# A change to a kernel

A Trainium2 kernel in raw Bass. Each change is traced through the code before it is run; then its result is given, and at the end why.

## The inputs

From the reference program:

~~~python
kernel_name = 'mk_flamingo_gated_d1_seqx_r4_b667d5'
~~~

The reference program's inputs, by name, type and shape:

~~~text
x: float32 [4, 512, 256]
ctx_1024: float32 [4, 1601, 256]
itok_BxS_0_511: int32 [4, 512]
g_xattn: float32 [1]
g_ffn: float32 [1]
L0_xattn_Wq: float32 [256, 256]
L0_xattn_Wkv: float32 [512, 256]
L0_xattn_Wo: float32 [256, 256]
L0_ffn_gate_w: float32 [8, 256]
L0_ffn_w1: float32 [8, 256, 1024]
L0_ffn_b1: float32 [8, 1024]
L0_ffn_w2: float32 [8, 1024, 256]
L0_ffn_b2: float32 [8, 256]
~~~

## The kernel

This version passes the check below. Parts that the changes do not touch are left out, as marked.

~~~python
from contextlib import ExitStack
import concourse.bass as bass
from concourse import mybir
P = 128
F32 = mybir.dt.float32
F16 = mybir.dt.float16
BF16 = mybir.dt.bfloat16
I32 = mybir.dt.int32
U8 = mybir.dt.uint8
U32 = mybir.dt.uint32
ALU = mybir.AluOpType
ACT = mybir.ActivationFunctionType
AX_X = mybir.AxisListType.X
HEADS, WIN, TOP_K = 16, 4, 2
EPS = 1e-5
MASKED = -3.0e38
X_SCALE, W_SCALE, H_SCALE = 64.0, 64.0, 4.0
W_UNSCALE = 1.0 / (H_SCALE * W_SCALE) / W_SCALE
def flamingo_layer(nc, x, ctx_in, seg, g_xattn, g_ffn, Wq, Wkv, Wo, gate_w, w1, b1, w2, b2, out):
    B, S, D = x.shape
    CTX = ctx_in.shape[1]
    E, _, F = w1.shape
    T = B * S // P
    TPB = S // P
    HD = D // HEADS
    KC = D // P
    FC = F // P
    NT = T * TOP_K + E - 1
    N_TOK = B * S
    CHUNKS = CTX // P
    UNITS = 4 * E
    UC = KC * F // 2
    assert TPB == 4 and KC == 2 and FC == 8 and T == 16 and UNITS == 2 * T and D == 256
    xd = nc.dram_tensor("tokens_split", (N_TOK + P, 2 * D), F16).ap()
    acc = nc.dram_tensor("rows_sum", (N_TOK + P, D), F32).ap()
    kvd = nc.dram_tensor("keys_values", (B * CTX, 2 * D), F32).ap()
# ... lines 37 to 46 left out
    with ExitStack() as ctx:
        def sb(name, shape, dt):
            return ctx.enter_context(nc.sbuf_tensor(name, shape, dt))
        def sem(name):
            return ctx.enter_context(nc.semaphore(name))
# ... lines 52 to 60 left out
        b1T = sb("b1T", [P, E * FC], F32)
# ... lines 62 to 73 left out
        ident16 = sb("ident16", [P, P], F16)
        before = sb("before", [P, P], F16)
# ... lines 76 to 129 left out
        def over(i, *dims, spare=spare):
            names = " ".join("abc"[:len(dims)])
            n = 1
            for d in dims:
                n *= d
            return spare[:, i:i + n].rearrange(f"p ({names}) -> p {names}", **dict(zip("abc", dims)))
# ... lines 136 to 153 left out
        r_end = sb("r_end", [P, E], F32)
# ... lines 155 to 169 left out
        slot_row = sb("slot_row", [P, NT], I32)
        slot_w = sb("slot_w", [P, NT], F32)
        l_cmp = over(0, NT, E, spare=kv_rest[0])
        l_e = flat_x2T[:, 2 * NT:3 * NT]
        tile_e = sb("tile_e", [P, NT], I32)
        gcol = sb("gcol", [P, 2, 1], I32)
        scol = sb("scol", [P, 2, 1], I32)
        sel0_16 = sel0.bitcast(F16)
        xg = [sel0_16[:, 512 * i:512 * i + 512] for i in range(2)]
        xT = [sel0_16[:, 1024 + 512 * i:1536 + 512 * i].rearrange("p (a c) -> p a c", a=4) for i in range(2)]
        y_sb = [sel0[:, 1024 + 256 * i:1280 + 256 * i] for i in range(2)]
        h32 = [sel1[:, 1024 * i:1024 * i + 1024] for i in range(2)]
        kv16 = kv_words.bitcast(F16)
        h_hi = [kv16[:, 1024 * i:1024 * i + 1024] for i in range(2)]
        h_lo = [kv16[:, 2048 + 1024 * i:3072 + 1024 * i] for i in range(2)]
        ps = ctx.enter_context(nc.psum_tensor("ps", [P, 8, 512], F32))
# ... lines 186 to 192 left out
        ps_x16 = ps[:, 0, :].bitcast(F16)
        ps_h = [ps[:, 1:3, :].rearrange("p a c -> p (a c)"), ps[:, 3:5, :].rearrange("p a c -> p (a c)")]
        ps_y = [ps[:, 5, :], ps[:, 6, :]]
# ... lines 196 to 206 left out
        block = ctx.enter_context(nc.Block())
        def wait(eng, name, value):
            if not isinstance(value, int) or value > 0:
                eng.wait_ge(s[name], value)
        def wait_apart(eng, name, value):
            wait(eng, name, value)
            if not isinstance(value, int):
                eng.sem_inc(s["unused"], 1)
        def half_count(t, parity):
            return 8 * (t - parity) + 16
        def attention_steps(eng, step, lead, lag):
            def fixed(t):
                step(t, t % 4, lambda d: 0 <= t + d < T)
            for t in range(-lead, 4):
                fixed(t)
            with eng.Fori(1, 3) as b:
                for k in range(4):
                    step(b * 4 + k, k, lambda d: True)
            for t in range(12, T + lag):
                fixed(t)
        def expert_steps(eng, step, lead, lag):
            def fixed(q):
                step(q, q % 2, lambda d: 0 <= q + d < NT)
            for q in range(-lead, 4):
                fixed(q)
            with eng.Fori(2, (NT - 4) // 2) as i:
                for k in range(2):
                    step(i * 2 + k, k, lambda d: True)
            for q in range((NT - 4) // 2 * 2, NT + lag):
                fixed(q)
        def at(v):
            return slice(v, v + 1) if isinstance(v, int) else bass.ds(v, 1)
        def tile_of(ap, v):
            return ap[:, at(v), :].rearrange("p o c -> p (o c)")
        def spread_mid(ap, n):
            return ap.rearrange("p (o c) -> p o c", o=1).to_broadcast([P, n, ap.shape[1]])
        def raw(u):
            return w_parts[:, at(u + 2), :, :].rearrange("p o a c -> p (o a c)").bitcast(F32)
        def part_of(u, a):
            return w_parts[:, at(u), a, :].rearrange("p o c -> p (o c)")
        def flag(eng):
            eng.wait_ge(s["seg_flag"], 1)
            return eng.value_load(general_i[0:1, 0:1], min_val=0, max_val=1)
        @block.sync
        def _(sp):
            sp.dma_start(segr_i[:, :], seg_tiles).then_inc(s["seg_in"], 16)
            sp.dma_start(seg_i, seg_row.to_broadcast([P, N_TOK])).then_inc(s["seg_in"], 16)
            sp.dma_start(wq_raw, Wq.rearrange("(o p) c -> p o c", p=P)).then_inc(s["wraw_in"], 16)
            sp.dma_start(wkv_raw, Wkv.rearrange("(o p) c -> p o c", p=P)).then_inc(s["wraw_in"], 16)
            sp.dma_start(wo_raw, Wo.rearrange("(o p) c -> p o c", p=P)).then_inc(s["wraw_in"], 16)
            sp.dma_start(ctx0, ctx_first).then_inc(s["ctx_in"], 16)
            sp.wait_ge(s["consts"], 6)
            sp.dma_start(xd[N_TOK:N_TOK + P, :], zeros[:, :]).then_inc(s["zero_out"], 16)
            sp.dma_start(acc[N_TOK:N_TOK + P, :], zeros.bitcast(F32)).then_inc(s["zero_out"], 16)
            def chunk(n, row):
                sp.dma_start(ctx_g, ctx_rows[bass.ds(row, P), :]).then_inc(s["g_ctx"], 16)
                sp.wait_ge(s["g_kv"], n + 1)
                sp.dma_start(kvd[bass.ds(row, P), :], kv_g).then_inc(s["g_stored"], 16)
                wait_apart(sp, "g_stored", n * 16 + 16)
            def weights_in(t, k):
                e = t // 2 if isinstance(t, int) else (t - k) // 2 + k // 2
                if k % 2 == 0:
                    src = w1_v[at(e), :, :, :].rearrange("o p k f -> p (o k) f")
                    shape = dict(k=KC)
                else:
                    src = w2_v[at(e), :, :, :].rearrange("o p c n -> p (o c) n")
                    shape = dict(k=FC)
                places = slice(2 * t + 2, 2 * t + 4) if isinstance(t, int) else bass.ds(t * 2 + 2, 2)
                dst = w_parts[:, places, :, :].rearrange("p u a c -> p (u a c)").bitcast(F32)\
                    .rearrange("p (k n) -> p k n", **shape)
                sp.dma_start(dst, src).then_inc(s[f"w_in{k}"], 16)
            for b in range(B):
                sp.wait_ge(s[f"x_in{b}"], 16)
            for t in range(4):
                weights_in(t, t)
            general = flag(sp)
            with sp.If(general > 0):
                sp.wait_ge(s["kv_done"], B)
                with sp.Fori(0, B) as b:
                    with sp.Fori(0, CHUNKS) as c:
                        chunk(b * (CHUNKS + 1) + c, b * CTX + c * P)
                    chunk(b * (CHUNKS + 1) + CHUNKS, b * CTX + (CTX - P))
            sp.wait_ge(s["seg_cast"], 1)
            def step(t, k, live):
                if live(4):
                    wait_apart(sp, f"w_in{k}", (t - k) * 4 + 16)
                    weights_in(t + 4, k)
                if live(-2):
                    wait_apart(sp, "xsplit_ok", t - 1)
                    sp.dma_start(xd_v[at(t - 2), :, :].rearrange("o p d -> p (o d)"),
                                 xsplit[:, k % 2, :]).then_inc(s[f"xd_out{k % 2}"], 16)
            attention_steps(sp, step, 0, 2)
            for b in range(B):
                sp.wait_ge(s["acc_ok"], TPB * (b + 1))
                sp.dma_start(acc_v[:, TPB * b:TPB * b + TPB, :],
                             xs[:, TPB * b:TPB * b + TPB, :]).then_inc(s["acc_out"], 16)
            sp.wait_ge(s["scattered"], 16 * NT)
            sp.dma_start(out_rows, acc[0:N_TOK, :]).then_inc(s["out_done"], 16)
            sp.wait_ge(s["out_done"], 16)
            for n in range(2):
                sp.wait_ge(s[f"xd_out{n}"], 16 * T // 2)
            sp.wait_ge(s["zero_out"], 32)
        @block.gpsimd
        def _(pool):
# ... lines 311 to 329 left out
            pool.wait_ge(s["aggr1"], T)
            pool.tensor_scalar(rstd1[:, :], mv1[:, :, 1], EPS, None, ALU.add).then_inc(s["var1"], 1)
            pool.wait_ge(s["var1"], 1)
            pool.tensor_tensor(rstd1[:, :], rstd1[:, :], half[:, :], ALU.pow).then_inc(s["rstd1_ok"], 1)
            general = flag(pool)
            def step(t, k, live):
                if live(1):
                    with pool.If(general > 0):
                        pool.wait_ge(s["g_stored"], 16 * B * (CHUNKS + 1))
                        pool.wait_ge(s["setup"], 1)
                        wait(pool, "aT_ps", t)
                        for j in range(WIN):
                            pool.tensor_copy(win_col[:, j, :], win_i[:, at(t + 1), j]).then_inc(s["g_col"], 1)
                        wait_apart(pool, "g_col", t * WIN + 2 * WIN)
                        for j in range(WIN):
                            pool.indirect_dma_start(sel[:, (k + 1) % 2, j, :], None, kvd,
                                                    bass.IndirectOffsetOnAxis(win_col[:, j, :], 0))\
                                .then_inc(s["g_rows"], 16)
                        pool.wait_ge(s["g_rows"], t * 16 * WIN + 32 * WIN)
                        for j in range(WIN):
                            pool.sem_inc(s["sel_ok"], 1)
                if live(-2):
                    pool.wait_ge(s["x2hi_ok"], t - 1)
                    n = k % 2
                    pool.tensor_tensor(xsplit[:, n, D:2 * D], x2[:, :], xsplit[:, n, 0:D], ALU.subtract)\
                        .then_inc(s["xsplit_ok"], 1)
                if live(0):
                    pool.wait_ge(s["prob_ok"], t + 1)
                    v = sel[:, k % 2, :, D:2 * D].rearrange("p j (h d) -> p j h d", d=HD)
                    pr = prob[:, k % 2, :, :].rearrange("p j (h o) -> p j h o", o=1).to_broadcast([P, WIN, HEADS, HD])
                    pool.tensor_tensor(v, v, pr, ALU.mult).then_inc(s["v_ok"], 1)
                if live(-1):
                    n = (k + 1) % 2
                    wait_apart(pool, "aggr2", t)
                    pool.tensor_scalar(var2[:, :], mv2[:, n, 1:2], EPS, X_SCALE ** -2, ALU.add, ALU.mult).then_inc(s["var2_ok"], 1)
                    pool.wait_ge(s["var2_ok"], t)
                    pool.tensor_tensor(rstd2[:, n, :], var2[:, :], half[:, 0:1], ALU.pow)\
                        .then_inc(s["rstd2_ok"], 1)
                if live(0):
                    pool.wait_ge(s["w_scaled"], t + 1)
                    pool.tensor_tensor(part_of(t * 2 + 1, 1), raw(t * 2 + 1), part_of(t * 2 + 1, 0), ALU.subtract)\
                        .then_inc(s["w_lo_ok1"], 1)
            attention_steps(pool, step, 1, 2)
            def add_b2(t):
                pool.wait_ge(s["b2_rows_ok"], t + 1)
                pool.tensor_tensor(xs[:, t, :], b2_rows[t % 4], xs[:, t, :], ALU.add).then_inc(s["acc_ok"], 1)
            for t in range(T):
                add_b2(t)
            for n in range(2):
                pool.wait_ge(s[f"xd_out{n}"], 16 * T // 2)
            pool.wait_ge(s["zero_out"], 32)
            pool.wait_ge(s["rt"], RT_LIST)
            def moe(q, k, live):
                if live(3):
                    n = (k + 1) % 2
                    wait(pool, f"gathered{n}", half_count(q + 1, n))
                    pool.tensor_copy(gcol[:, n, :], slot_row[:, at(q + 3)]).then_inc(s["gcol_ok"], 1)
                    wait(pool, "gcol_ok", q + 4)
                    wait_apart(pool, "xT_ps", q + 2)
                    pool.indirect_dma_start(xg[n], None, xd, bass.IndirectOffsetOnAxis(gcol[:, n, :], 0))\
                        .then_inc(s[f"gathered{n}"], 16)
                if live(-1):
                    n = (k + 1) % 2
                    if isinstance(q, int) and q == 1:
                        pool.wait_ge(s["acc_out"], 16 * B)
                    wait(pool, "scattered", q * 16 - 16)
                    pool.tensor_copy(scol[:, n, :], slot_row[:, at(q - 1)]).then_inc(s["scol_ok"], 1)
                    wait(pool, "scol_ok", q)
                    wait_apart(pool, "y_ok", q)
                    pool.indirect_dma_start(acc, bass.IndirectOffsetOnAxis(scol[:, n, :], 0), y_sb[n], None,
                                            compute_op=ALU.add).then_inc(s["scattered"], 16)
            expert_steps(pool, moe, 3, 1)
            pool.wait_ge(s["scattered"], 16 * NT)
        @block.scalar
        def _(act):
            act.dma_start(gates[:, 0:1], g_xattn.rearrange("(o n) -> o n", o=1).to_broadcast([P, 1]))\
# ... lines 406 to 419 left out
            act.activation(gateT[:, :, :].rearrange("p k c -> p (k c)"), ps_a[:, 0:KC * E], ACT.Copy)\
                .then_inc(s["small_T"], 1)
            act.activation(b1T[:, :], ps_a[:, 64:64 + E * FC], ACT.Copy).then_inc(s["small_T"], 1)
            for b in range(B):
                act.wait_ge(s["ctxT_ps"], b + 1)
# ... lines 425 to 434 left out
            def chunk(n):
                act.wait_ge(s["g_ctxT_ps"], n + 1)
                act.activation(ctxT_g.rearrange("p k c -> p (k c)"), ps_t[:, 0:256], ACT.Copy).then_inc(s["g_ctxT"], 1)
                act.wait_ge(s["g_kv_ps"], n + 1)
                act.activation(kv_g, ps_sel[:, 0, :], ACT.Copy).then_inc(s["g_kv"], 1)
# ... lines 440 to 442 left out
            def step(t, k, live):
                if live(1):
                    act.wait_ge(s["xnT_ps"], t + 2)
                    wait(act, "q_ps", t + 1)
                    act.activation(xnT[:, :, :].rearrange("p k c -> p (k c)"), ps_t[:, 0:256], ACT.Copy)\
                        .then_inc(s["xnT_ok"], 1)
                if live(-1):
                    act.wait_ge(s["aT_ps"], t)
                    wait(act, "o_ps", t - 1)
                    act.activation(aT[:, :, :].rearrange("p k c -> p (k c)"), ps_a[:, 0:256], ACT.Copy)\
                        .then_inc(s["aT_ok"], 1)
                if live(0):
                    act.wait_ge(s[f"w_in{k}"], (t - k) * 4 + 16)
                    wait_apart(act, "w_lo_ok0", t)
                    act.activation(part_of(t * 2, 0), raw(t * 2), ACT.Copy, scale=W_SCALE).then_inc(s["w_hi_ok0"], 1)
                if live(-2):
                    act.wait_ge(s["x2T_ps"], t - 1)
                    wait(act, "logit_ps", t - 2)
                    act.activation(x2T[:, :, :].rearrange("p k c -> p (k c)"), ps_t[:, 256:512], ACT.Copy)\
                        .then_inc(s["x2T_ok"], 1)
                if live(0):
                    act.wait_ge(s["shifted"], t + 1)
                    act.activation(prob[:, k % 2, :, :].rearrange("p j h -> p (j h)"),
                                   score[:, k % 2, :, :].rearrange("p j h -> p (j h)"), ACT.Exp,
                                   scale=float(HD) ** -0.5).then_inc(s["exped"], 1)
                if live(1):
                    with act.If(general < 1):
                        wait(act, "aT_ps", t)
                        for j in range(WIN):
                            act.wait_ge(s["sel_ps"], t * WIN + (WIN + j + 1))
                            act.activation(sel[:, (k + 1) % 2, j, :], ps_sel[:, j, :], ACT.Copy)\
                                .then_inc(s["sel_ok"], 1)
                if live(-2):
                    act.wait_ge(s["logit_ps"], t - 1)
                    act.activation(tile_of(logit, t - 2), ps_a[:, 256:256 + E], ACT.Copy, scale=1.0 / X_SCALE)\
                        .then_inc(s["logit_ok"], 1)
                if live(0):
                    act.wait_ge(s[f"w_in{k}"], (t - k) * 4 + 16)
                    wait_apart(act, "w_lo_ok1", t)
                    act.activation(part_of(t * 2 + 1, 0), raw(t * 2 + 1), ACT.Copy, scale=W_SCALE)\
                        .then_inc(s["w_hi_ok1"], 1)
                    wait_apart(act, "w_hi_ok1", t + 1)
                    act.activation(raw(t * 2 + 1), raw(t * 2 + 1), ACT.Copy, scale=W_SCALE)\
                        .then_inc(s["w_scaled"], 1)
            attention_steps(act, step, 1, 2)
            act.wait_ge(s["rt"], RT_SHIFT)
            act.activation(r_ex[:, :, :], r_tmp[:, :, :], ACT.Exp).then_inc(s["rt_exp"], 1)
            act.activation(var2[:, :], half[:, 0:1], ACT.Silu).then_inc(s["unused"], 1)
            for g in range(4):
                act.wait_ge(s["combT_ps"], g + 1)
# ... lines 493 to 497 left out
                act.activation(b2_rows[t % 4], b2_bank[t % 4][:, 0:D], ACT.Copy).then_inc(s["b2_rows_ok"], 1)
            def moe(q, k, live):
                if live(0):
                    e = act.value_load(tile_e[0:1, at(q)], min_val=0, max_val=E - 1)
                    biases = b1T[:, bass.ds(e * FC, FC)]
                    wait(act, "hlo_ok", q * 2 - 2)
                    for c in range(FC):
                        if c % 4 == 0:
                            act.wait_ge(s["h_ps"], q * 2 + (c // 4 + 1))
                        act.activation(h32[k][:, c * P:c * P + P], ps_h[k][:, c * P:c * P + P], ACT.Silu,
                                       bias=biases[:, c:c + 1], scale=1.0 / (X_SCALE * W_SCALE))\
                            .then_inc(s["silu_ok"], 1)
            act.wait_ge(s["rt"], RT_LIST)
            expert_steps(act, moe, 0, 0)
        @block.tensor
        def _(pe):
            pe.wait_ge(s["consts"], 8)
# ... lines 515 to 524 left out
            for c in range(KC):
                pe.transpose(ps_a[:, c * E:c * E + E], gate_raw[:, c * P:c * P + P], ident[0:E, 0:E])
            pe.transpose(ps_a[:, 64:64 + E * FC], b1_raw[:, :], ident[0:E * FC, 0:E * FC]).then_inc(s["ps_small"], 1)
            pe.wait_ge(s["seg_f"], 1)
            pe.wait_ge(s["wT"], 4)
# ... lines 530 to 544 left out
            def chunk(n):
                pe.wait_ge(s["g_ctx"], n * 16 + 16)
                for c in range(KC):
                    mm = pe.transpose(ps_t[:, P * c:P * c + P], ctx_g[:, c * P:c * P + P], ident[:, :])
                mm.then_inc(s["g_ctxT_ps"], 1)
                pe.wait_ge(s["g_ctxT"], n + 1)
                for c in range(KC):
                    mm = pe.matmul(ps_sel[:, 0, :], ctxT_g[:, c, :], WkvT[:, c, :], start=(c == 0), stop=(c == KC - 1))
                mm.then_inc(s["g_kv_ps"], 1)
# ... lines 554 to 557 left out
            def step(t, k, live):
                if live(1):
                    pe.wait_ge(s["xn_ok"], t + 2)
                    wait(pe, "xnT_ok", t + 1)
                    for c in range(KC):
                        mm = pe.transpose(ps_t[:, c * P:c * P + P], xn[:, c * P:c * P + P], ident[:, :])
                    mm.then_inc(s["xnT_ps"], 1)
                if live(-1):
                    pe.wait_ge(s["v_ok"], t)
                    wait(pe, "aT_ok", t - 1)
                    wait(pe, "logit_ok", t - 2)
                    for c in range(KC):
                        for j in range(WIN):
                            mm = pe.matmul(ps_a[:, c * P:c * P + P], sel[:, (k + 1) % 2, j, D + c * P:D + c * P + P],
                                           ident[:, :], start=(j == 0), stop=(j == WIN - 1))
                    mm.then_inc(s["aT_ps"], 1)
                if live(-2):
                    if live(1):
                        pe.wait_ge(s["xnT_ok"], t + 2)
                    pe.wait_ge(s["x2_ok"], t - 1)
                    for c in range(KC):
                        mm = pe.transpose(ps_t[:, 256 + c * P:256 + c * P + P], x2[:, c * P:c * P + P], ident[:, :])
                    mm.then_inc(s["x2T_ps"], 1)
                if live(-1):
                    pe.wait_ge(s["aT_ok"], t)
                    wait(pe, "x1_ok", t - 1)
                    for c in range(KC):
                        mm = pe.matmul(ps_o[:, 0:D], aT[:, c, :], WoT[:, c, :], start=(c == 0), stop=(c == KC - 1))
                    mm.then_inc(s["o_ps"], 1)
                if live(1):
                    with pe.If(general < 1):
                        pe.wait_ge(s["hot_ok"], t + 2)
                        for j in range(WIN):
                            wait(pe, "sel_ok", t * WIN + (j + 1))
                            for m in range(3):
                                if isinstance(t, int):
                                    rows = kv3[:, m, (t + 1) // TPB, :]
                                else:
                                    rows = kv3[:, m, bass.ds(pe_batch[0] + (1 if k == 3 else 0), 1), :]\
                                        .rearrange("p o c -> p (o c)")
                                mm = pe.matmul(ps_sel[:, j, :], onehot[:, (k + 1) % 2, j, :], rows,
                                               start=(m == 0), stop=(m == 2))
                            mm.then_inc(s["sel_ps"], 1)
                if live(-2):
                    pe.wait_ge(s["x2T_ok"], t - 1)
                    if live(-1):
                        pe.wait_ge(s["aT_ok"], t)
                    for c in range(KC):
                        mm = pe.matmul(ps_a[:, 256:256 + E], x2T[:, c, :], gateT[:, c, :],
                                       start=(c == 0), stop=(c == KC - 1))
                    mm.then_inc(s["logit_ps"], 1)
                if live(1):
                    pe.wait_ge(s["xnT_ok"], t + 2)
                    wait(pe, "kprod", t + 1)
                    for c in range(KC):
                        mm = pe.matmul(ps_q[:, 0:D], xnT[:, c, :], WqT[:, c, :], start=(c == 0), stop=(c == KC - 1))
                    mm.then_inc(s["q_ps"], 1)
            pe_batch = [None]
            def attention_pe():
                def fixed(t):
                    step(t, t % 4, lambda d: 0 <= t + d < T)
                for t in range(-1, 4):
                    fixed(t)
                with pe.Fori(1, 3) as b:
                    pe_batch[0] = b
                    for k in range(4):
                        step(b * 4 + k, k, lambda d: True)
                for t in range(12, T + 2):
                    fixed(t)
            attention_pe()
            pe.wait_ge(s["rt"], RT_PAIRS)
            m16 = r_m16[:, :, :].rearrange("p t e -> p (t e)")
            pe.matmul(ps_q[:, 0:P], before[:, :], m16, start=True, stop=True)
            pe.matmul(ps_q[:, P:2 * P], ones16[:, :], m16, start=True, stop=True).then_inc(s["rt_ps"], 1)
            pe.wait_ge(s["rt"], RT_COMB)
            for t in range(T):
                mm = pe.transpose(ps_sel[0:E, t // 4, (t % 4) * P:(t % 4) * P + P], r_comb[:, t, :], ident[:, :])
                if t % 4 == 3:
                    mm.then_inc(s["combT_ps"], 1)
            def b2_part(t):
                if t < 4:
                    pe.wait_ge(s["combT_ok"], 4)
                wait(pe, "b2_rows_ok", t - 3)
                pe.matmul(b2_bank[t % 4][:, 0:D], r_combT[:, t, :], b2_sb[:, :], start=True, stop=True)\
                    .then_inc(s["b2_ps"], 1)
            for t in range(T):
                b2_part(t)
            for n in range(2 * T):
                if n % T == 0:
                    pe.wait_ge(s["rt"], RT_HOT + n // T)
                mm = pe.matmul(ps_o[:, 0:3 * NT], row_hot[:, n, :],
                               col_val[:, n, :, :].rearrange("p i q -> p (i q)"),
                               start=(n == 0), stop=(n == 2 * T - 1))
            mm.then_inc(s["list_ps"], 1)
            pe.wait_ge(s["w_lo_ok0"], T)
            pe.wait_ge(s["w_lo_ok1"], T)
            pe.wait_ge(s["b2_rows_ok"], T)
            expert_of = [pe.alloc_register(f"expert_{n}") for n in range(2)]
            expert_before = [pe.alloc_register(f"expert_before_{n}") for n in range(2)]
            w_bytes = w_parts[:, :, :, :].rearrange("p u a c -> p (u a c)").bitcast(U8)
            def expert_byte(register):
                return pe.snap(pe.snap(register, min_val=0, max_val=E - 1) * (4 * 2 * UC * 2))
            def weights_at(first, unit, part, column, n):
                return w_bytes[:, bass.ds(first + (((unit * 2 + part) * UC + column) * 2), n * 2)].bitcast(F16)
            def moe(q, k, live):
                n = (k + 1) % 2
                if live(1):
                    if isinstance(q, int) and q == -1:
                        pe.reg_load(expert_of[n], tile_e[0:1, q + 1:q + 2])
                    up_first = expert_byte(expert_of[n])
                    pe.wait_ge(s["xT_ok"], q + 2)
                    wait(pe, "silu_ok", q * FC)
                if live(-1):
                    down_first = expert_byte(expert_before[n])
                    wait(pe, "y_ok", q - 2)
                for c in range(FC):
                    if live(1):
                        products = []
                        for kc in range(KC):
                            hi = weights_at(up_first, kc, 0, c * P, P)
                            lo = weights_at(up_first, kc, 1, c * P, P)
                            products += [(hi, xT[n][:, kc, :]), (hi, xT[n][:, KC + kc, :]), (lo, xT[n][:, kc, :])]
                        for i, (w, xx) in enumerate(products):
                            mm = pe.matmul(ps_h[n][:, c * P:c * P + P], w, xx, start=(i == 0),
                                           stop=(i == len(products) - 1))
                        if c % 4 == 3:
                            mm.then_inc(s["h_ps"], 1)
                    if live(-1):
                        if c % 4 == 0:
                            pe.wait_ge(s["hlo_ok"], q * 2 + (c // 4 - 1))
                        rhi = weights_at(down_first, KC + c // 4, 0, c % 4 * D, D)
                        rlo = weights_at(down_first, KC + c // 4, 1, c % 4 * D, D)
                        hi, lo = h_hi[n][:, c * P:c * P + P], h_lo[n][:, c * P:c * P + P]
                        pe.matmul(ps_y[n][:, 0:D], hi, rhi, start=(c == 0), stop=False)
                        pe.matmul(ps_y[n][:, 0:D], hi, rlo, start=False, stop=False)
                        mm = pe.matmul(ps_y[n][:, 0:D], lo, rhi, start=False, stop=(c == FC - 1))
                        if c == FC - 1:
                            mm.then_inc(s["y_ps"], 1)
                    if live(2) and c == FC // 2:
                        wait(pe, f"gathered{k}", half_count(q + 2, k))
                        wait(pe, "xT_ok", q + 2)
                        for h in range(4):
                            mm = pe.transpose(ps_x16[:, h * P:h * P + P], xg[k][:, h * P:h * P + P], ident16[:, :])
                        mm.then_inc(s["xT_ps"], 1)
                if k == 1:
                    for m in range(2):
                        if live(m):
                            pe.reg_mov(expert_before[(k + m) % 2], expert_of[(k + m) % 2])
                    if live(3):
                        both = slice(q + 2, q + 4) if isinstance(q, int) else bass.ds(q + 2, 2)
                        pe.reg_load([expert_of[1], expert_of[0]], tile_e[0:1, both])
            expert_steps(pe, moe, 2, 1)
        @block.vector
        def _(dve):
            v = nc.vector
            dve.wait_ge(s["consts"], 13)
            v.tensor_copy(ident16[:, :], ident[:, :]).then_inc(s["cast_consts"], 1)
            v.tensor_copy(iota[:, :], iota_i[:, :]).then_inc(s["cast_consts"], 1)
            v.tensor_copy(part[:, :], part_i[:, :]).then_inc(s["cast_consts"], 1)
            v.tensor_copy(tok16[:, :], tok_i[:, :]).then_inc(s["cast_consts"], 1)
            v.tensor_copy(iota16[:, :], iota_i[:, :]).then_inc(s["cast_consts"], 1)
            dve.wait_ge(s["cast_consts"], 5)
            v.tensor_scalar(pad_row[:, :], part[:, 0:1], float(N_TOK + 1), None, ALU.add).then_inc(s["cast_consts"], 1)
            dve.wait_ge(s["seg_in"], 32)
            v.tensor_copy(segr[:, :], segr_i[:, :]).then_inc(s["seg_f"], 1)
            v.tensor_scalar(seg16[:, :], seg_i, 2047.0, -8.0, ALU.min, ALU.max).then_inc(s["seg_cast"], 1)
            dve.wait_ge(s["seg_cast"], 1)
            v.tensor_reduce(seg_max[:, :], seg16[:, :], AX_X, ALU.max).then_inc(s["seg_cast"], 1)
            dve.wait_ge(s["seg_cast"], 2)
            v.tensor_scalar(general_i[:, :], seg_max[:, :], float(P), None, ALU.is_ge).then_inc(s["seg_flag"], 1)
            for b in range(B):
                dve.wait_ge(s[f"x_in{b}"], 16)
# ... lines 730 to 737 left out
            for j in range(WIN):
                v.tensor_scalar(mask[:, :, j], segt[:, :], float(j), MASKED, ALU.is_lt, ALU.mult)
                v.tensor_scalar(win_f[:, :, j], segt[:, :], float(-j), 0.0, ALU.add, ALU.max).then_inc(s["seg_cast"], 1)
            dve.wait_ge(s["seg_cast"], 3 + WIN)
            for b in range(B):
# ... lines 743 to 833 left out
            def link(ins):
                done[0] += 1
                ins.then_inc(s["rt"], 1)
                dve.wait_ge(s["rt"], done[0])
            def by_expert(ap):
                return ap.rearrange("p (t o) -> p t o", o=1).to_broadcast([P, T, E])
# ... lines 840 to 899 left out
            def over_tiles(value, n):
                return value.rearrange("p (n o) -> p n o", o=1).to_broadcast([P, value.shape[1], n])
# ... lines 902 to 914 left out
                dve.wait_ge(s[f"xd_out{n}"], 16 * T // 2)
            link(v.tensor_tensor(l_cmp[:, :, :], spread_mid(r_end[:, :], NT), tiles, ALU.is_le))
            link(v.tensor_reduce(l_e[:, :], l_cmp[:, :, :], AX_X, ALU.add))
            link(v.tensor_scalar(tile_e[:, :], l_e[:, :], float(E - 1), None, ALU.min))
            dve.wait_ge(s["list_ps"], 1)
            link(v.tensor_scalar(l_empty[:, :], ps_o[:, 0:NT], 0.5, pad_row[:, 0:1], ALU.is_lt, ALU.mult))
            link(v.tensor_scalar(l_idx[:, :], ps_o[:, 0:NT], -1.0, None, ALU.add))
            v.tensor_scalar(l_w[:, :], ps_o[:, 2 * NT:3 * NT], W_UNSCALE, None, ALU.mult)
            link(v.tensor_tensor(slot_row[:, :], l_idx[:, :], l_empty[:, :], ALU.add))
            link(v.scalar_tensor_tensor(out=slot_w[:, :], in0=ps_o[:, NT:2 * NT], scalar=W_UNSCALE,
                                        in1=l_w[:, :], op0=ALU.mult, op1=ALU.add))
            assert done[0] == RT_LIST
            def moe(q, k, live):
                if live(0):
                    for h in range(2):
                        cols = slice(512 * h, 512 * h + 512)
                        dve.wait_ge(s["silu_ok"], q * FC + 4 * (h + 1))
                        wait(dve, "y_ps", q - 1)
                        v.tensor_scalar(h_hi[k][:, cols], h32[k][:, cols], H_SCALE, None, ALU.mult)\
                            .then_inc(s["hhi_ok"], 1)
                        dve.wait_ge(s["hhi_ok"], q * 2 + (h + 1))
                        v.scalar_tensor_tensor(out=h_lo[k][:, cols], in0=h32[k][:, cols], scalar=H_SCALE,
                                               in1=h_hi[k][:, cols], op0=ALU.mult, op1=ALU.subtract)\
                            .then_inc(s["hlo_ok"], 1)
                if live(2):
                    dve.wait_ge(s["xT_ps"], q + 3)
                    wait(dve, "h_ps", q * 2 + 2)
                    v.tensor_copy(xT[k].rearrange("p a c -> p (a c)"), ps_x16[:, 0:512]).then_inc(s["xT_ok"], 1)
                if live(-1):
                    n = (k + 1) % 2
                    dve.wait_ge(s["y_ps"], q)
                    wait(dve, "scattered", q * 16 - 32)
                    v.tensor_scalar(y_sb[n], ps_y[n][:, 0:D], slot_w[:, at(q - 1)], None, ALU.mult)\
                        .then_inc(s["y_ok"], 1)
            expert_steps(dve, moe, 2, 1)
RT_SHIFT, RT_PAIRS, RT_COMB, RT_HOT, RT_LIST = 2, 10, 13, 37, 45
_INS = ["x", "ctx_1024", "itok_BxS_0_511", "g_xattn", "g_ffn", "L0_xattn_Wq", "L0_xattn_Wkv", "L0_xattn_Wo",
        "L0_ffn_gate_w", "L0_ffn_w1", "L0_ffn_b1", "L0_ffn_w2", "L0_ffn_b2"]
def kernel(**inputs):
# ... lines 954 to 959 left out
    for name in _INS:
        a = _np.ascontiguousarray(inputs[name])
        arrays[f"in_{name}"] = a
        args.append(nc.dram_tensor(f"in_{name}", a.shape, _mybir.dt.from_np(a.dtype), kind="ExternalInput").ap())
    shape = inputs["x"].shape
    args.append(nc.dram_tensor("out_0", shape, _mybir.dt.float32, kind="ExternalOutput").ap())
# ... lines 966 to 969 left out
~~~

## The check

Each version is built for the chip and then run in the instruction-level simulator with its race detector on. The run must end, and the outputs must be finite and agree with the reference within bounds. A version can fail by a data race, a semaphore race, a deadlock, NaN or inf, wrong values, a read of memory that it has not written, or a refusal by the build. The simulator fills memory that was never written with NaN and refuses most reads of bytes that still belong to an earlier tile. The race detector takes semaphore waits and drains, with what follows from them, as order. Queue order serves between TensorE's matmuls and transposes, except in the row-tile case below; on another engine it does not order a compute instruction's write after an earlier compute instruction's read, whatever the distance. It also counts as data races, when nothing orders them, two engines on one PSUM bank and 32-partition quadrant, reads included; two matmuls from different row tiles of one tiling mode into one bank and quadrant; and two Pool instructions in which different Q7 cores both read or both write the same 16 partitions, the cores being counted from each operand's start partition. A wait on an engine's compute instruction covers its earlier compute instructions. Most reads of SBUF or PSUM bytes last written under another tensor's name are refused, padding included.

## Change 1, to the kernel above

~~~diff
--- before.py
+++ after.py
@@ -1,4 +1,4 @@
-from contextlib import ExitStack
+from contextlib import ExitStack, nullcontext
 import concourse.bass as bass
 from concourse import mybir
 P = 128
@@ -26,6 +26,8 @@
     KC = D // P
     FC = F // P
     NT = T * TOP_K + E - 1
+    FULL = T * TOP_K
+    LAST_LOOPED = (FULL - 3) // 4 * 4
     N_TOK = B * S
     CHUNKS = CTX // P
     UNITS = 4 * E
@@ -172,6 +174,7 @@
         l_cmp = over(0, NT, E, spare=kv_rest[0])
         l_e = flat_x2T[:, 2 * NT:3 * NT]
         tile_e = sb("tile_e", [P, NT], I32)
+        tiles_i = sb("tiles_i", [P, 1], I32)
         gcol = sb("gcol", [P, 2, 1], I32)
         scol = sb("scol", [P, 2, 1], I32)
         sel0_16 = sel0.bitcast(F16)
@@ -226,14 +229,18 @@
                 fixed(t)
         def expert_steps(eng, step, lead, lag):
             def fixed(q):
-                step(q, q % 2, lambda d: 0 <= q + d < NT)
+                step(q, q % 4, lambda d: 0 <= q + d < NT)
             for q in range(-lead, 4):
                 fixed(q)
-            with eng.Fori(2, (NT - 4) // 2) as i:
-                for k in range(2):
-                    step(i * 2 + k, k, lambda d: True)
-            for q in range((NT - 4) // 2 * 2, NT + lag):
+            with eng.Fori(1, LAST_LOOPED // 4) as i:
+                for k in range(4):
+                    step(i * 4 + k, k, lambda d: True)
+            for q in range(LAST_LOOPED, NT + lag):
                 fixed(q)
+        def tile_count(eng):
+            return eng.value_load(tiles_i[0:1, 0:1], min_val=FULL, max_val=NT)
+        def filled(eng, tiles, q):
+            return eng.If(tiles > q) if isinstance(q, int) and q >= FULL else nullcontext()
         def at(v):
             return slice(v, v + 1) if isinstance(v, int) else bass.ds(v, 1)
         def tile_of(ap, v):
@@ -296,11 +303,13 @@
                     sp.dma_start(xd_v[at(t - 2), :, :].rearrange("o p d -> p (o d)"),
                                  xsplit[:, k % 2, :]).then_inc(s[f"xd_out{k % 2}"], 16)
             attention_steps(sp, step, 0, 2)
+            sp.wait_ge(s["rt"], RT_LIST)
             for b in range(B):
                 sp.wait_ge(s["acc_ok"], TPB * (b + 1))
                 sp.dma_start(acc_v[:, TPB * b:TPB * b + TPB, :],
                              xs[:, TPB * b:TPB * b + TPB, :]).then_inc(s["acc_out"], 16)
-            sp.wait_ge(s["scattered"], 16 * NT)
+            tiles = tile_count(sp)
+            wait_apart(sp, "scattered", tiles * 16)
             sp.dma_start(out_rows, acc[0:N_TOK, :]).then_inc(s["out_done"], 16)
             sp.wait_ge(s["out_done"], 16)
             for n in range(2):
@@ -379,27 +388,30 @@
                 pool.wait_ge(s[f"xd_out{n}"], 16 * T // 2)
             pool.wait_ge(s["zero_out"], 32)
             pool.wait_ge(s["rt"], RT_LIST)
+            tiles = tile_count(pool)
             def moe(q, k, live):
                 if live(3):
                     n = (k + 1) % 2
-                    wait(pool, f"gathered{n}", half_count(q + 1, n))
-                    pool.tensor_copy(gcol[:, n, :], slot_row[:, at(q + 3)]).then_inc(s["gcol_ok"], 1)
-                    wait(pool, "gcol_ok", q + 4)
-                    wait_apart(pool, "xT_ps", q + 2)
-                    pool.indirect_dma_start(xg[n], None, xd, bass.IndirectOffsetOnAxis(gcol[:, n, :], 0))\
-                        .then_inc(s[f"gathered{n}"], 16)
+                    with filled(pool, tiles, q + 3):
+                        wait(pool, f"gathered{n}", half_count(q + 1, n))
+                        pool.tensor_copy(gcol[:, n, :], slot_row[:, at(q + 3)]).then_inc(s["gcol_ok"], 1)
+                        wait(pool, "gcol_ok", q + 4)
+                        wait_apart(pool, "xT_ps", q + 2)
+                        pool.indirect_dma_start(xg[n], None, xd, bass.IndirectOffsetOnAxis(gcol[:, n, :], 0))\
+                            .then_inc(s[f"gathered{n}"], 16)
                 if live(-1):
                     n = (k + 1) % 2
                     if isinstance(q, int) and q == 1:
                         pool.wait_ge(s["acc_out"], 16 * B)
-                    wait(pool, "scattered", q * 16 - 16)
-                    pool.tensor_copy(scol[:, n, :], slot_row[:, at(q - 1)]).then_inc(s["scol_ok"], 1)
-                    wait(pool, "scol_ok", q)
-                    wait_apart(pool, "y_ok", q)
-                    pool.indirect_dma_start(acc, bass.IndirectOffsetOnAxis(scol[:, n, :], 0), y_sb[n], None,
-                                            compute_op=ALU.add).then_inc(s["scattered"], 16)
+                    with filled(pool, tiles, q - 1):
+                        wait(pool, "scattered", q * 16 - 16)
+                        pool.tensor_copy(scol[:, n, :], slot_row[:, at(q - 1)]).then_inc(s["scol_ok"], 1)
+                        wait(pool, "scol_ok", q)
+                        wait_apart(pool, "y_ok", q)
+                        pool.indirect_dma_start(acc, bass.IndirectOffsetOnAxis(scol[:, n, :], 0), y_sb[n], None,
+                                                compute_op=ALU.add).then_inc(s["scattered"], 16)
             expert_steps(pool, moe, 3, 1)
-            pool.wait_ge(s["scattered"], 16 * NT)
+            wait_apart(pool, "scattered", tiles * 16)
         @block.scalar
         def _(act):
             act.dma_start(gates[:, 0:1], g_xattn.rearrange("(o n) -> o n", o=1).to_broadcast([P, 1]))\
@@ -498,16 +510,19 @@
                 act.activation(b2_rows[t % 4], b2_bank[t % 4][:, 0:D], ACT.Copy).then_inc(s["b2_rows_ok"], 1)
             def moe(q, k, live):
                 if live(0):
-                    e = act.value_load(tile_e[0:1, at(q)], min_val=0, max_val=E - 1)
-                    biases = b1T[:, bass.ds(e * FC, FC)]
-                    wait(act, "hlo_ok", q * 2 - 2)
-                    for c in range(FC):
-                        if c % 4 == 0:
-                            act.wait_ge(s["h_ps"], q * 2 + (c // 4 + 1))
-                        act.activation(h32[k][:, c * P:c * P + P], ps_h[k][:, c * P:c * P + P], ACT.Silu,
-                                       bias=biases[:, c:c + 1], scale=1.0 / (X_SCALE * W_SCALE))\
-                            .then_inc(s["silu_ok"], 1)
+                    n = k % 2
+                    with filled(act, tiles, q):
+                        e = act.value_load(tile_e[0:1, at(q)], min_val=0, max_val=E - 1)
+                        biases = b1T[:, bass.ds(e * FC, FC)]
+                        wait(act, "hlo_ok", q * 2 - 2)
+                        for c in range(FC):
+                            if c % 4 == 0:
+                                act.wait_ge(s["h_ps"], q * 2 + (c // 4 + 1))
+                            act.activation(h32[n][:, c * P:c * P + P], ps_h[n][:, c * P:c * P + P], ACT.Silu,
+                                           bias=biases[:, c:c + 1], scale=1.0 / (X_SCALE * W_SCALE))\
+                                .then_inc(s["silu_ok"], 1)
             act.wait_ge(s["rt"], RT_LIST)
+            tiles = tile_count(act)
             expert_steps(act, moe, 0, 0)
         @block.tensor
         def _(pe):
@@ -652,60 +667,88 @@
             pe.wait_ge(s["w_lo_ok0"], T)
             pe.wait_ge(s["w_lo_ok1"], T)
             pe.wait_ge(s["b2_rows_ok"], T)
-            expert_of = [pe.alloc_register(f"expert_{n}") for n in range(2)]
-            expert_before = [pe.alloc_register(f"expert_before_{n}") for n in range(2)]
+            pe.wait_ge(s["rt"], RT_LIST)
+            tiles = tile_count(pe)
+            expert_of = [pe.alloc_register(f"expert_{n}") for n in range(4)]
+            expert_before = {n: pe.alloc_register(f"expert_before_{n}") for n in (3, 0)}
             w_bytes = w_parts[:, :, :, :].rearrange("p u a c -> p (u a c)").bitcast(U8)
             def expert_byte(register):
                 return pe.snap(pe.snap(register, min_val=0, max_val=E - 1) * (4 * 2 * UC * 2))
             def weights_at(first, unit, part, column, n):
                 return w_bytes[:, bass.ds(first + (((unit * 2 + part) * UC + column) * 2), n * 2)].bitcast(F16)
+            def up_chunk(q, n, c, first):
+                products = []
+                for kc in range(KC):
+                    hi = weights_at(first, kc, 0, c * P, P)
+                    lo = weights_at(first, kc, 1, c * P, P)
+                    products += [(hi, xT[n][:, kc, :]), (hi, xT[n][:, KC + kc, :]), (lo, xT[n][:, kc, :])]
+                for i, (w, xx) in enumerate(products):
+                    mm = pe.matmul(ps_h[n][:, c * P:c * P + P], w, xx, start=(i == 0), stop=(i == len(products) - 1))
+                if c % 4 == 3:
+                    mm.then_inc(s["h_ps"], 1)
+            def up_start(q):
+                wait(pe, "xT_ok", q + 1)
+                wait_apart(pe, "silu_ok", (q - 1) * FC)
+            def down_chunk(q, n, c, first):
+                if c % 4 == 0:
+                    pe.wait_ge(s["hlo_ok"], q * 2 + (c // 4 + 1))
+                rhi = weights_at(first, KC + c // 4, 0, c % 4 * D, D)
+                rlo = weights_at(first, KC + c // 4, 1, c % 4 * D, D)
+                hi, lo = h_hi[n][:, c * P:c * P + P], h_lo[n][:, c * P:c * P + P]
+                pe.matmul(ps_y[n][:, 0:D], hi, rhi, start=(c == 0), stop=False)
+                pe.matmul(ps_y[n][:, 0:D], hi, rlo, start=False, stop=False)
+                mm = pe.matmul(ps_y[n][:, 0:D], lo, rhi, start=False, stop=(c == FC - 1))
+                if c == FC - 1:
+                    mm.then_inc(s["y_ps"], 1)
+            def turn(q, n):
+                wait(pe, f"gathered{n}", half_count(q, n))
+                wait(pe, "xT_ok", q)
+                for h in range(4):
+                    mm = pe.transpose(ps_x16[:, h * P:h * P + P], xg[n][:, h * P:h * P + P], ident16[:, :])
+                mm.then_inc(s["xT_ps"], 1)
             def moe(q, k, live):
                 n = (k + 1) % 2
-                if live(1):
-                    if isinstance(q, int) and q == -1:
-                        pe.reg_load(expert_of[n], tile_e[0:1, q + 1:q + 2])
-                    up_first = expert_byte(expert_of[n])
-                    pe.wait_ge(s["xT_ok"], q + 2)
-                    wait(pe, "silu_ok", q * FC)
-                if live(-1):
-                    down_first = expert_byte(expert_before[n])
-                    wait(pe, "y_ok", q - 2)
-                for c in range(FC):
+                up, down = expert_of[(k + 1) % 4], expert_before.get((k - 1) % 4, expert_of[(k - 1) % 4])
+                if isinstance(q, int) and q == -1:
+                    pe.reg_load(up, tile_e[0:1, 0:1])
+                if isinstance(q, int) and q + 1 >= FULL:
                     if live(1):
-                        products = []
-                        for kc in range(KC):
-                            hi = weights_at(up_first, kc, 0, c * P, P)
-                            lo = weights_at(up_first, kc, 1, c * P, P)
-                            products += [(hi, xT[n][:, kc, :]), (hi, xT[n][:, KC + kc, :]), (lo, xT[n][:, kc, :])]
-                        for i, (w, xx) in enumerate(products):
-                            mm = pe.matmul(ps_h[n][:, c * P:c * P + P], w, xx, start=(i == 0),
-                                           stop=(i == len(products) - 1))
-                        if c % 4 == 3:
-                            mm.then_inc(s["h_ps"], 1)
+                        with filled(pe, tiles, q + 1):
+                            first = expert_byte(up)
+                            up_start(q + 1)
+                            for c in range(FC):
+                                up_chunk(q + 1, n, c, first)
+                    if live(2):
+                        with filled(pe, tiles, q + 2):
+                            turn(q + 2, n ^ 1)
+                    with filled(pe, tiles, q - 1):
+                        first = expert_byte(down)
+                        wait(pe, "y_ok", q - 2)
+                        for c in range(FC):
+                            down_chunk(q - 1, n, c, first)
+                else:
+                    if live(1):
+                        up_first = expert_byte(up)
+                        up_start(q + 1)
                     if live(-1):
-                        if c % 4 == 0:
-                            pe.wait_ge(s["hlo_ok"], q * 2 + (c // 4 - 1))
-                        rhi = weights_at(down_first, KC + c // 4, 0, c % 4 * D, D)
-                        rlo = weights_at(down_first, KC + c // 4, 1, c % 4 * D, D)
-                        hi, lo = h_hi[n][:, c * P:c * P + P], h_lo[n][:, c * P:c * P + P]
-                        pe.matmul(ps_y[n][:, 0:D], hi, rhi, start=(c == 0), stop=False)
-                        pe.matmul(ps_y[n][:, 0:D], hi, rlo, start=False, stop=False)
-                        mm = pe.matmul(ps_y[n][:, 0:D], lo, rhi, start=False, stop=(c == FC - 1))
-                        if c == FC - 1:
-                            mm.then_inc(s["y_ps"], 1)
-                    if live(2) and c == FC // 2:
-                        wait(pe, f"gathered{k}", half_count(q + 2, k))
-                        wait(pe, "xT_ok", q + 2)
-                        for h in range(4):
-                            mm = pe.transpose(ps_x16[:, h * P:h * P + P], xg[k][:, h * P:h * P + P], ident16[:, :])
-                        mm.then_inc(s["xT_ps"], 1)
-                if k == 1:
+                        down_first = expert_byte(down)
+                        wait(pe, "y_ok", q - 2)
+                    for c in range(FC):
+                        if live(1):
+                            up_chunk(q + 1, n, c, up_first)
+                        if live(-1):
+                            down_chunk(q - 1, n, c, down_first)
+                        if live(2) and c == FC // 2:
+                            with filled(pe, tiles, q + 2):
+                                turn(q + 2, n ^ 1)
+                if k == 3:
                     for m in range(2):
                         if live(m):
-                            pe.reg_mov(expert_before[(k + m) % 2], expert_of[(k + m) % 2])
-                    if live(3):
-                        both = slice(q + 2, q + 4) if isinstance(q, int) else bass.ds(q + 2, 2)
-                        pe.reg_load([expert_of[1], expert_of[0]], tile_e[0:1, both])
+                            pe.reg_mov(expert_before[(k + m) % 4], expert_of[(k + m) % 4])
+                    if live(2):
+                        count = min(4, NT - 2 - q) if isinstance(q, int) else 4
+                        some = slice(q + 2, q + 2 + count) if isinstance(q, int) else bass.ds(q + 2, count)
+                        pe.reg_load([expert_of[(1 + m) % 4] for m in range(count)], tile_e[0:1, some])
             expert_steps(pe, moe, 2, 1)
         @block.vector
         def _(dve):
@@ -915,6 +958,7 @@
                 dve.wait_ge(s[f"xd_out{n}"], 16 * T // 2)
             link(v.tensor_tensor(l_cmp[:, :, :], spread_mid(r_end[:, :], NT), tiles, ALU.is_le))
             link(v.tensor_reduce(l_e[:, :], l_cmp[:, :, :], AX_X, ALU.add))
+            v.tensor_copy(tiles_i[:, :], r_end[:, E - 1:E])
             link(v.tensor_scalar(tile_e[:, :], l_e[:, :], float(E - 1), None, ALU.min))
             dve.wait_ge(s["list_ps"], 1)
             link(v.tensor_scalar(l_empty[:, :], ps_o[:, 0:NT], 0.5, pad_row[:, 0:1], ALU.is_lt, ALU.mult))
@@ -924,28 +968,32 @@
             link(v.scalar_tensor_tensor(out=slot_w[:, :], in0=ps_o[:, NT:2 * NT], scalar=W_UNSCALE,
                                         in1=l_w[:, :], op0=ALU.mult, op1=ALU.add))
             assert done[0] == RT_LIST
+            tiles = tile_count(dve)
             def moe(q, k, live):
-                if live(0):
-                    for h in range(2):
-                        cols = slice(512 * h, 512 * h + 512)
-                        dve.wait_ge(s["silu_ok"], q * FC + 4 * (h + 1))
-                        wait(dve, "y_ps", q - 1)
-                        v.tensor_scalar(h_hi[k][:, cols], h32[k][:, cols], H_SCALE, None, ALU.mult)\
-                            .then_inc(s["hhi_ok"], 1)
-                        dve.wait_ge(s["hhi_ok"], q * 2 + (h + 1))
-                        v.scalar_tensor_tensor(out=h_lo[k][:, cols], in0=h32[k][:, cols], scalar=H_SCALE,
-                                               in1=h_hi[k][:, cols], op0=ALU.mult, op1=ALU.subtract)\
-                            .then_inc(s["hlo_ok"], 1)
+                n, m = k % 2, (k + 1) % 2
+                if live(0):
+                    with filled(dve, tiles, q):
+                        for h in range(2):
+                            cols = slice(512 * h, 512 * h + 512)
+                            dve.wait_ge(s["silu_ok"], q * FC + 4 * (h + 1))
+                            wait(dve, "y_ps", q - 1)
+                            v.tensor_scalar(h_hi[n][:, cols], h32[n][:, cols], H_SCALE, None, ALU.mult)\
+                                .then_inc(s["hhi_ok"], 1)
+                            dve.wait_ge(s["hhi_ok"], q * 2 + (h + 1))
+                            v.scalar_tensor_tensor(out=h_lo[n][:, cols], in0=h32[n][:, cols], scalar=H_SCALE,
+                                                   in1=h_hi[n][:, cols], op0=ALU.mult, op1=ALU.subtract)\
+                                .then_inc(s["hlo_ok"], 1)
                 if live(2):
-                    dve.wait_ge(s["xT_ps"], q + 3)
-                    wait(dve, "h_ps", q * 2 + 2)
-                    v.tensor_copy(xT[k].rearrange("p a c -> p (a c)"), ps_x16[:, 0:512]).then_inc(s["xT_ok"], 1)
+                    with filled(dve, tiles, q + 2):
+                        dve.wait_ge(s["xT_ps"], q + 3)
+                        wait(dve, "h_ps", q * 2 + 2)
+                        v.tensor_copy(xT[n].rearrange("p a c -> p (a c)"), ps_x16[:, 0:512]).then_inc(s["xT_ok"], 1)
                 if live(-1):
-                    n = (k + 1) % 2
-                    dve.wait_ge(s["y_ps"], q)
-                    wait(dve, "scattered", q * 16 - 32)
-                    v.tensor_scalar(y_sb[n], ps_y[n][:, 0:D], slot_w[:, at(q - 1)], None, ALU.mult)\
-                        .then_inc(s["y_ok"], 1)
+                    with filled(dve, tiles, q - 1):
+                        dve.wait_ge(s["y_ps"], q)
+                        wait(dve, "scattered", q * 16 - 32)
+                        v.tensor_scalar(y_sb[m], ps_y[m][:, 0:D], slot_w[:, at(q - 1)], None, ALU.mult)\
+                            .then_inc(s["y_ok"], 1)
             expert_steps(dve, moe, 2, 1)
 RT_SHIFT, RT_PAIRS, RT_COMB, RT_HOT, RT_LIST = 2, 10, 13, 37, 45
 _INS = ["x", "ctx_1024", "itok_BxS_0_511", "g_xattn", "g_ffn", "L0_xattn_Wq", "L0_xattn_Wkv", "L0_xattn_Wo",
~~~

### Trace

1. The diff, hunk by hunk.
 - Import: `nullcontext`.
 - Constants: `FULL`, `LAST_LOOPED`.
 - New SBUF tensor `tiles_i`, [P,1] int32.
 - `expert_steps`: k becomes q % 4 and the loop does four steps per trip; helpers `tile_count` and `filled` are added.
 - sync: a wait on `rt`, then a load of the count; the `scattered` target becomes `tiles * 16`.
 - gpsimd: gather and scatter go inside `filled`; the final wait changes.
 - scalar: the Silu step goes inside `filled`, with `h32[n]`, `ps_h[n]`.
 - tensor: a wait on `rt`; four `expert_of` registers and two `expert_before`; helpers `up_chunk`, `up_start`, `down_chunk`, `turn`; a serial tail.
 - vector: `tiles_i` is written, and the step goes inside `filled`.

2. Constants. `UNITS == 2 * T` with T = 16 gives E = 8. NT = 32 + 7 = 39, FULL = 32, LAST_LOOPED = 29 // 4 * 4 = 28. Fixed steps run from -lead to 3, `Fori(1, 7)` covers q = 4..27, and the fixed tail runs 28..39 (38 on scalar). The loop body uses `lambda d: True`. Its furthest tile is 27 + 3 = 30, below FULL, so leaving looped steps unconditional is right: `filled` returns `nullcontext()` for a non-int q.

3. Is the count really between 32 and 39? 4096 assignments in 128-row tiles over 8 experts give a sum of ceilings of at least 32 and at most floor((4096 + 8·127)/128) = 39. `l_cmp` compares `r_end` with `tiles` and sums into the expert number, so the last column of `r_end` is the end of the last expert. The lines that build `r_end` are left out; its unit follows from `tile_e`, which is indexed per tile. The range matches `min_val=FULL, max_val=NT`.

4. Who writes `tiles_i` before the loads? `v.tensor_copy(tiles_i[:, :], r_end[:, E - 1:E])` has no increment, but the next `link(...)` for `tile_e` increments `rt` and waits, and a wait on a later compute instruction of that engine covers it. `r_end` is already read by the linked `l_cmp`. Sync, gpsimd, scalar and tensor each wait for `RT_LIST` = 45 before `tile_count`; vector has passed its own wait on 45. The added copy adds no `rt` count, so `assert done[0] == RT_LIST` holds. The Python name `tiles` on vector is the array until `l_cmp` is emitted and is rebound only after the assert. All five reads are ordered.

5. Does sync's new wait close a cycle? `RT_LIST` needs `list_ps` and `xd_out`; sync has issued the `xd_out` stores in `attention_steps`, before the wait. `acc_out` is waited on by gpsimd only at q == 1, after its own `RT_LIST`. In the printed lines nothing before `RT_LIST` needs `acc_out` (partly left out: scalar's b2 waits). Tensor's wait comes after it has issued the `list_ps` matmuls and its waits on `w_lo_ok` and `b2_rows_ok`. No cycle is seen.

6. Semaphore totals with skipped tiles. Filled tiles are a prefix 0..tiles-1, so every cumulative count stays dense. `gathered`: tile 33 (q = 30, n = 1) first waits half_count(31, 1) = 256, the 16 gathers of tiles 1..31. `scattered`: one scatter per filled tile, 16·tiles in all, which is the target of sync and of gpsimd's last wait. With tiles = 32, the tile-31 scatter at q = 32 has q - 1 = 31 < FULL and is unconditional. Tensor runs `down_chunk(31)` at q = 32 under `nullcontext`, and vector's y for tile 31 likewise. The counts agree.

7. Tensor registers, first trips. q = -1, k = 3: `reg_load(up, tile_e[0:1, 0:1])` puts tile 0 in expert_of[0]. After the step, before[0] takes it, and tiles 1..4 go to registers 1, 2, 3, 0. q = 0: up = [1], tile 1. q = 1: up = [2], down = before[0], tile 0. q = 2: up = [3], down = [1], tile 1. q = 3: up = [0], tile 4; down = [2], tile 2. Then before[3] = tile 3, before[0] = tile 4, and tiles 5..8 are loaded. q = 4: down = before[3], tile 3. All match.

8. Last trips. q = 27 loads 29..32. q = 31 loads 33..36. At q = 35 count = min(4, 39 - 2 - 35) = 2, so 37 and 38 go to registers 1 and 2; before[3] is tile 35 and before[0] tile 36. q = 37: down = before[0], tile 36, and up = [2], tile 38. q = 38: down = [1], tile 37. q = 39: down = [2], tile 38, and no load, since `live(2)` is false. No access passes column 38. Each use takes a fresh `pe.snap`, so no stale value is used. The four-register load extends a list form already used with two; whether the builder caps the list is not printed.

9. Parities. For tile q+1 or q-1, n = (k+1) % 2; `turn(q + 2, n ^ 1)` uses the parity of q. At q = -2, k = 2, n = 1, so slot 0 for tile 0. Scalar and vector reduce k by `n = k % 2`; gpsimd keeps (k+1) % 2 for q+3 and q-1. No index reaches 2 in a two-slot list: the old `h32[k]`, `xT[k]` and `xg[k]` are all replaced.

10. Are the tensor waits unchanged? `up_start(q + 1)` waits `xT_ok` q + 2 and `silu_ok` q·8, as before. `down_chunk(q - 1)` waits `hlo_ok` 2q - 2 + c // 4 + 1 = 2q + c // 4 - 1, the old value. `turn(q + 2)` waits `xT_ok` q + 2, so vector has read the old `ps_x16`. The `y_ok` wait of q - 2 frees `ps_y`. The Trainium skill's PSUM page says two engines must not be on one bank and quadrant at once; these waits still separate them, and up, down and transpose use banks 1-4, 5-6 and 0.

11. Could the serial tail deadlock? q = 31 with tile 32 filled: up(32) needs vector's xT copy from its q = 30, which needs `turn(32)` at tensor q = 30: issued. `turn(33)` needs the gather at gpsimd q = 30, behind scatter 28 at q = 29, which needs y 28 from tensor q = 29: done. down(30) needs `hlo_ok` of 30, written at vector q = 30 before that copy. q = 32: up(33) needs vector q = 31: silu of 31, `y_ps` 30, `xT_ps` 34, `h_ps` 64, all from tensor q ≤ 31. Vector's y of tile 30 comes after its xT copy, as tensor's down follows its turn. The pattern repeats without a cycle.

12. Accumulation groups. In the serial tail each up chunk closes its group before the next start flag in the bank; in the mixed branch down chunks write another bank. The page's warning that `first_mm` clears a whole bank does no harm to finished data.

13. Weighing. No fault was found. The riskiest new access is the load of `tiles_i` on five engines; the `link` on `tile_e` together with the `RT_LIST` waits closes it. What remains is builder limits on register lists and register count, and left-out lines. Forecast: the version passes.

Verdict before the run: it passes the check (chance of passing: 83 in 100).

### Result

The version passed the check.

## Why change 1 passed

A near version read memory that it had not written, or went out of bounds:

~~~text
RuntimeError: Attempt to read data for sbuf tensor tiles_i (id: 74) accessed memory that's uninitialized
~~~

From that version to this one:

~~~diff
--- before.py
+++ after.py
@@ -668,4 +668,5 @@
             pe.wait_ge(s["w_lo_ok1"], T)
             pe.wait_ge(s["b2_rows_ok"], T)
+            pe.wait_ge(s["rt"], RT_LIST)
             tiles = tile_count(pe)
             expert_of = [pe.alloc_register(f"expert_{n}") for n in range(4)]
~~~

The place most easily broken is the read of `tiles_i` on five engines. Vector writes it with `v.tensor_copy(tiles_i[:, :], r_end[:, E - 1:E])`, which carries no increment. The next `link(...)`, for `tile_e`, increments `rt` and waits on it, and by the check's text a wait on an engine's compute instruction covers its earlier compute instructions. Sync, gpsimd, scalar and tensor each run `wait_ge(s["rt"], RT_LIST)` before `tile_count`, so the copy has landed.

The near version differs by one line: it lacks tensor's `pe.wait_ge(s["rt"], RT_LIST)`. Its message names `tiles_i` as uninitialized. Tensor's remaining waits there are `w_lo_ok0`, `w_lo_ok1` and `b2_rows_ok`, and none depends in the printed lines on vector's copy. Its last earlier `rt` wait is `RT_HOT + n // T`, at most 38, below 45. So tensor could load the count before it was written; the message does not name the engine, but the one-line difference makes tensor's load the likely reader.

The rule comes from the check and the message: a value load must be ordered after another engine's write by a semaphore wait. The Trainium skill agrees that engines run in parallel and synchronize only through semaphores.

In the kernel before the change, tensor's first `tile_e` load, at q == -1, came after the wait on `gathered0` for 16 in its step q == -2; gpsimd issues that gather only after its own `RT_LIST` wait, so the load was ordered.

On a chip. No chip run of this version is shown, and a pass in the simulator leaves that open.

The trace in hindsight. The forecast was right. Step 4 decided it: it names the unincremented copy, the linked instruction after it, and the `RT_LIST` wait on each of the four other engines. The near version fails when tensor's wait is gone.

The counts hold on recount: NT = 39, `LAST_LOOPED` = 28, count = 2 at q = 35, 256 for `half_count(31, 1)`.

The pass settles the doubt of steps 8 and 13 over the four-register `reg_load`, and the no-cycle findings of steps 5 and 11 for the inputs run. Steps 3 and 5 rested in part on left-out lines: how `r_end` is built, and the omitted waits. How many of tiles 32 to 38 were filled in the run is not shown.

To carry over. When a change adds a register load of a freshly computed SBUF value on several engines, check for each engine separately that a semaphore wait covering the write stands before the load.
